# Pair schedule packed from 256 to 248 units per pass: mixed-factor steps, step-granular block placement and relocated dense rows

A Trainium2 kernel in raw Bass, reviewed for correctness before it was run.

## The reference

~~~python
import numpy as np
import jax
import jax.numpy as jnp
def _softmax(x, axis=-1):
    return jax.nn.softmax(x, axis=axis)
def _gelu(x):
    return jax.nn.gelu(x, approximate=True)
def _silu(x):
    return jax.nn.silu(x)
def _sigmoid(x):
    return jax.nn.sigmoid(x)
def _layernorm(x, axis=-1, eps=1e-05):
    m = jnp.mean(x, axis=axis, keepdims=True)
    v = jnp.var(x, axis=axis, keepdims=True)
    return (x - m) / jnp.sqrt(v + eps)
def _scatter_add(tgt, idx, src, axis=0):
    return tgt.at[idx].add(src)
def _segment_sum(src, seg, n):
    return jax.ops.segment_sum(src, seg, n)
kernel_name = 'mk_dlrm_tower_d1_rec_r8_578936'
def setup_inputs(seed: int=0):
    np.random.seed(seed)
    _w = jnp.asarray
    def _rec_inputs():
        import jax
        import jax.numpy as jnp
        _tk = jax.random.key(seed)
        dense_ctx = jax.random.normal(jax.random.fold_in(_tk, 190), (1024, 16), jnp.float32)
        ids = jnp.stack([jax.random.randint(jax.random.fold_in(_tk, 200 + f), (1024,), 0, v, jnp.int32) for f, v in enumerate([1250, 125000, 12500, 12500, 1250, 1000, 1000, 125000, 1000, 125000, 12500, 1250, 1250, 1250, 1000, 12500, 1000, 1250, 1250, 1250, 1000, 1250, 1000, 1000, 12500, 1000, 1250, 12500, 1000, 1250, 1000, 1000])], axis=1)
        tbl_0 = 0.05 * jax.random.normal(jax.random.fold_in(_tk, 500 + 0), (1250, 64), jnp.float32)
        tbl_1 = 0.05 * jax.random.normal(jax.random.fold_in(_tk, 500 + 1), (125000, 64), jnp.float32)
        tbl_2 = 0.05 * jax.random.normal(jax.random.fold_in(_tk, 500 + 2), (12500, 64), jnp.float32)
        tbl_3 = 0.05 * jax.random.normal(jax.random.fold_in(_tk, 500 + 3), (12500, 64), jnp.float32)
        tbl_4 = 0.05 * jax.random.normal(jax.random.fold_in(_tk, 500 + 4), (1250, 64), jnp.float32)
        tbl_5 = 0.05 * jax.random.normal(jax.random.fold_in(_tk, 500 + 5), (1000, 64), jnp.float32)
        tbl_6 = 0.05 * jax.random.normal(jax.random.fold_in(_tk, 500 + 6), (1000, 64), jnp.float32)
        tbl_7 = 0.05 * jax.random.normal(jax.random.fold_in(_tk, 500 + 7), (125000, 64), jnp.float32)
        tbl_8 = 0.05 * jax.random.normal(jax.random.fold_in(_tk, 500 + 8), (1000, 64), jnp.float32)
        tbl_9 = 0.05 * jax.random.normal(jax.random.fold_in(_tk, 500 + 9), (125000, 64), jnp.float32)
        tbl_10 = 0.05 * jax.random.normal(jax.random.fold_in(_tk, 500 + 10), (12500, 64), jnp.float32)
        tbl_11 = 0.05 * jax.random.normal(jax.random.fold_in(_tk, 500 + 11), (1250, 64), jnp.float32)
        tbl_12 = 0.05 * jax.random.normal(jax.random.fold_in(_tk, 500 + 12), (1250, 64), jnp.float32)
        tbl_13 = 0.05 * jax.random.normal(jax.random.fold_in(_tk, 500 + 13), (1250, 64), jnp.float32)
        tbl_14 = 0.05 * jax.random.normal(jax.random.fold_in(_tk, 500 + 14), (1000, 64), jnp.float32)
        tbl_15 = 0.05 * jax.random.normal(jax.random.fold_in(_tk, 500 + 15), (12500, 64), jnp.float32)
        tbl_16 = 0.05 * jax.random.normal(jax.random.fold_in(_tk, 500 + 16), (1000, 64), jnp.float32)
        tbl_17 = 0.05 * jax.random.normal(jax.random.fold_in(_tk, 500 + 17), (1250, 64), jnp.float32)
        tbl_18 = 0.05 * jax.random.normal(jax.random.fold_in(_tk, 500 + 18), (1250, 64), jnp.float32)
        tbl_19 = 0.05 * jax.random.normal(jax.random.fold_in(_tk, 500 + 19), (1250, 64), jnp.float32)
        tbl_20 = 0.05 * jax.random.normal(jax.random.fold_in(_tk, 500 + 20), (1000, 64), jnp.float32)
        tbl_21 = 0.05 * jax.random.normal(jax.random.fold_in(_tk, 500 + 21), (1250, 64), jnp.float32)
        tbl_22 = 0.05 * jax.random.normal(jax.random.fold_in(_tk, 500 + 22), (1000, 64), jnp.float32)
        tbl_23 = 0.05 * jax.random.normal(jax.random.fold_in(_tk, 500 + 23), (1000, 64), jnp.float32)
        tbl_24 = 0.05 * jax.random.normal(jax.random.fold_in(_tk, 500 + 24), (12500, 64), jnp.float32)
        tbl_25 = 0.05 * jax.random.normal(jax.random.fold_in(_tk, 500 + 25), (1000, 64), jnp.float32)
        tbl_26 = 0.05 * jax.random.normal(jax.random.fold_in(_tk, 500 + 26), (1250, 64), jnp.float32)
        tbl_27 = 0.05 * jax.random.normal(jax.random.fold_in(_tk, 500 + 27), (12500, 64), jnp.float32)
        tbl_28 = 0.05 * jax.random.normal(jax.random.fold_in(_tk, 500 + 28), (1000, 64), jnp.float32)
        tbl_29 = 0.05 * jax.random.normal(jax.random.fold_in(_tk, 500 + 29), (1250, 64), jnp.float32)
        tbl_30 = 0.05 * jax.random.normal(jax.random.fold_in(_tk, 500 + 30), (1000, 64), jnp.float32)
        tbl_31 = 0.05 * jax.random.normal(jax.random.fold_in(_tk, 500 + 31), (1000, 64), jnp.float32)
        _rk = jax.random.fold_in(_tk, 7)
        W_top1 = 0.0606339 * jax.random.normal(jax.random.fold_in(_tk, 801), (272, 512), jnp.float32)
        W_top2 = 0.0441942 * jax.random.normal(jax.random.fold_in(_tk, 802), (512, 256), jnp.float32)
        W_top3 = 0.0625 * jax.random.normal(jax.random.fold_in(_tk, 803), (256, 1), jnp.float32)
        b_top1 = jnp.zeros((512,), jnp.float32)
        b_top2 = jnp.zeros((256,), jnp.float32)
        return (dense_ctx, ids, tbl_0, tbl_1, tbl_2, tbl_3, tbl_4, tbl_5, tbl_6, tbl_7, tbl_8, tbl_9, tbl_10, tbl_11, tbl_12, tbl_13, tbl_14, tbl_15, tbl_16, tbl_17, tbl_18, tbl_19, tbl_20, tbl_21, tbl_22, tbl_23, tbl_24, tbl_25, tbl_26, tbl_27, tbl_28, tbl_29, tbl_30, tbl_31, W_top1, b_top1, W_top2, b_top2, W_top3)
    dense_ctx, ids, tbl_0, tbl_1, tbl_2, tbl_3, tbl_4, tbl_5, tbl_6, tbl_7, tbl_8, tbl_9, tbl_10, tbl_11, tbl_12, tbl_13, tbl_14, tbl_15, tbl_16, tbl_17, tbl_18, tbl_19, tbl_20, tbl_21, tbl_22, tbl_23, tbl_24, tbl_25, tbl_26, tbl_27, tbl_28, tbl_29, tbl_30, tbl_31, W_top1, b_top1, W_top2, b_top2, W_top3 = _rec_inputs()
    def _L0_rec_setup():
        import jax, jax.numpy as jnp
        import numpy as np
        EMB_DIM = 64
        NUM_FIELDS = 32
        NUM_PAIRS = NUM_FIELDS * (NUM_FIELDS - 1) // 2
        D1 = 256
        BATCH = 256
        key = jax.random.key(seed)
        k1, k2, k3 = jax.random.split(key, 3)
        feat_emb = jax.random.normal(k1, (BATCH, NUM_FIELDS, EMB_DIM), dtype=jnp.float32)
        lim_k = float(np.sqrt(6.0 / (EMB_DIM + EMB_DIM)))
        kernel = jax.random.uniform(k2, (EMB_DIM, NUM_PAIRS, EMB_DIM), minval=-lim_k, maxval=lim_k, dtype=jnp.float32)
        lim_w = float(np.sqrt(6.0 / (NUM_PAIRS + D1)))
        W = jax.random.uniform(k3, (D1, NUM_PAIRS), minval=-lim_w, maxval=lim_w, dtype=jnp.float32)
        b = jnp.zeros((D1,), dtype=jnp.float32)
        return {'feat_emb': feat_emb, 'kernel': kernel, 'W': W, 'b': b}
    _L0_rec_all = _L0_rec_setup()
    _L0_rec_in = {k: v for k, v in _L0_rec_all.items() if k in ('kernel', 'W', 'b')}
    del _L0_rec_all
    return {'dense_ctx': dense_ctx, 'ids': ids, 'tbl_0': tbl_0, 'tbl_1': tbl_1, 'tbl_2': tbl_2, 'tbl_3': tbl_3, 'tbl_4': tbl_4, 'tbl_5': tbl_5, 'tbl_6': tbl_6, 'tbl_7': tbl_7, 'tbl_8': tbl_8, 'tbl_9': tbl_9, 'tbl_10': tbl_10, 'tbl_11': tbl_11, 'tbl_12': tbl_12, 'tbl_13': tbl_13, 'tbl_14': tbl_14, 'tbl_15': tbl_15, 'tbl_16': tbl_16, 'tbl_17': tbl_17, 'tbl_18': tbl_18, 'tbl_19': tbl_19, 'tbl_20': tbl_20, 'tbl_21': tbl_21, 'tbl_22': tbl_22, 'tbl_23': tbl_23, 'tbl_24': tbl_24, 'tbl_25': tbl_25, 'tbl_26': tbl_26, 'tbl_27': tbl_27, 'tbl_28': tbl_28, 'tbl_29': tbl_29, 'tbl_30': tbl_30, 'tbl_31': tbl_31, 'W_top1': W_top1, 'b_top1': b_top1, 'W_top2': W_top2, 'b_top2': b_top2, 'W_top3': W_top3, 'L0_rec_kernel': _L0_rec_in['kernel'], 'L0_rec_W': _L0_rec_in['W'], 'L0_rec_b': _L0_rec_in['b']}
def reference(dense_ctx, ids, tbl_0, tbl_1, tbl_2, tbl_3, tbl_4, tbl_5, tbl_6, tbl_7, tbl_8, tbl_9, tbl_10, tbl_11, tbl_12, tbl_13, tbl_14, tbl_15, tbl_16, tbl_17, tbl_18, tbl_19, tbl_20, tbl_21, tbl_22, tbl_23, tbl_24, tbl_25, tbl_26, tbl_27, tbl_28, tbl_29, tbl_30, tbl_31, W_top1, b_top1, W_top2, b_top2, W_top3, L0_rec_kernel, L0_rec_W, L0_rec_b):
    import jax
    import jax.numpy as jnp
    def _L0_rec_ref(feat_emb, kernel, W, b):
        import jax, jax.numpy as jnp
        import numpy as np
        EMB_DIM = 64
        NUM_FIELDS = 32
        NUM_PAIRS = NUM_FIELDS * (NUM_FIELDS - 1) // 2
        D1 = 256
        BATCH = 256
        num_fields = feat_emb.shape[1]
        rows, cols = np.triu_indices(num_fields, k=1)
        p = feat_emb[:, rows, :]
        q = feat_emb[:, cols, :]
        pij = jnp.einsum('bpe,dpe,bpd->bp', p, kernel, q)
        return pij @ W.T + b
    e = jnp.stack([tbl_0[ids[:, 0]], tbl_1[ids[:, 1]], tbl_2[ids[:, 2]], tbl_3[ids[:, 3]], tbl_4[ids[:, 4]], tbl_5[ids[:, 5]], tbl_6[ids[:, 6]], tbl_7[ids[:, 7]], tbl_8[ids[:, 8]], tbl_9[ids[:, 9]], tbl_10[ids[:, 10]], tbl_11[ids[:, 11]], tbl_12[ids[:, 12]], tbl_13[ids[:, 13]], tbl_14[ids[:, 14]], tbl_15[ids[:, 15]], tbl_16[ids[:, 16]], tbl_17[ids[:, 17]], tbl_18[ids[:, 18]], tbl_19[ids[:, 19]], tbl_20[ids[:, 20]], tbl_21[ids[:, 21]], tbl_22[ids[:, 22]], tbl_23[ids[:, 23]], tbl_24[ids[:, 24]], tbl_25[ids[:, 25]], tbl_26[ids[:, 26]], tbl_27[ids[:, 27]], tbl_28[ids[:, 28]], tbl_29[ids[:, 29]], tbl_30[ids[:, 30]], tbl_31[ids[:, 31]]], axis=1)
    z = _L0_rec_ref(e, L0_rec_kernel, L0_rec_W, L0_rec_b)
    z = z.reshape(z.shape[0], -1)
    h = jnp.concatenate([z, dense_ctx], axis=1)
    h = jnp.maximum(h @ W_top1 + b_top1, 0.0)
    h = jnp.maximum(h @ W_top2 + b_top2, 0.0)
    y = h @ W_top3
    return y
_drawn_inputs = setup_inputs
def setup_inputs(seed=0):
    import zlib
    import numpy as np
    out = dict(_drawn_inputs(seed))
    spreads = {'b_top1': (0.0, 0.1), 'b_top2': (0.0, 0.1), 'L0_rec_b': (0.0, 0.1)}
    factors = {'tbl_0': 3.415,
     'tbl_1': 3.217,
     'tbl_2': 3.405,
     'tbl_3': 3.231,
     'tbl_4': 3.594,
     'tbl_5': 3.265,
     'tbl_6': 3.116,
     'tbl_7': 3.077,
     'tbl_8': 3.344,
     'tbl_9': 2.946,
     'tbl_10': 3.409,
     'tbl_11': 3.097,
     'tbl_12': 3.148,
     'tbl_13': 3.492,
     'tbl_14': 3.197,
     'tbl_15': 3.256,
     'tbl_16': 3.382,
     'tbl_17': 3.08,
     'tbl_18': 3.412,
     'tbl_19': 2.936,
     'tbl_20': 3.023,
     'tbl_21': 3.476,
     'tbl_22': 3.531,
     'tbl_23': 3.113,
     'tbl_24': 3.219,
     'tbl_25': 3.124,
     'tbl_26': 3.24,
     'tbl_27': 3.385,
     'tbl_28': 3.569,
     'tbl_29': 3.36,
     'tbl_30': 3.25,
     'tbl_31': 3.29}
    for name, (base, spread) in spreads.items():
        noise = np.random.default_rng([zlib.crc32(name.encode()), seed]).standard_normal(out[name].shape)
        drawn = base * np.exp(spread * noise) if base else spread * noise
        out[name] = jnp.asarray(drawn.astype(out[name].dtype))
    for name, factor in factors.items():
        out[name] = (out[name] * factor).astype(out[name].dtype)
    return out
~~~

## The kernel before

This version passed the check below.

~~~python
import numpy as np
import concourse.bass as bass
from concourse import mybir
from contextlib import ExitStack
F32 = mybir.dt.float32
F32R = mybir.dt.float32r
I32 = mybir.dt.int32
ALU = mybir.AluOpType
ACT = mybir.ActivationFunctionType
FIELDS, DIM, BATCH, DENSE = 32, 64, 1024, 16
P = 128
ROWS = 512
PASSES = BATCH // ROWS
BT = ROWS // P
BLOCKS = FIELDS // 2
NBLOCKS = PASSES * BLOCKS
UNITS = BLOCKS * BLOCKS
STEPS = UNITS // 2
NSTEPS = PASSES * STEPS
QUADS = STEPS // 2
NQUADS = PASSES * QUADS
CHUNK = 16
CHUNKS = UNITS // CHUNK
QUAD_UNITS = 4
KSLOTS = 8
BUFS = 3
AHEAD = 2
K_AHEAD = 3
XSLOTS = 6
EARLY = 10
Q_UNITS = 64
QUARTERS = UNITS // Q_UNITS
Q_QUADS = Q_UNITS // QUAD_UNITS
C_OUT, H1, H2 = 256, 512, 256
PAIR_ROWS = QUARTERS * P
def pass_units():
    units = []
    for n in range(BLOCKS):
        if n % 2:
            units += [(2 * n - 1, n - 1), (2 * n + 1, n)]
        for m in range(n):
            units += [(2 * n + 1, m), (2 * n, m)]
    return units
PASS_UNITS = pass_units()
def unit_pairs(unit):
    j, m = unit
    return [(i, j) if i < j else None for i in (2 * m, 2 * m + 1)]
def pij_row(w, half):
    q, v = w // Q_UNITS, w % Q_UNITS
    return P * q + 32 * (v % 4) + 2 * (v // 4) + half
FREE_ROWS = [divmod(pij_row(2 * s, 1), P) for s in range(STEPS) if unit_pairs(PASS_UNITS[2 * s])[1] is None]
assert 2 * len(FREE_ROWS) == DENSE
def quad_block(k):
    units = PASS_UNITS[QUAD_UNITS * (k % QUADS):QUAD_UNITS * (k % QUADS + 1)]
    return k // QUADS * BLOCKS + max(j // 2 for j, _ in units)
def block_places():
    first, last = {}, {}
    for k in range(NQUADS):
        for j, _ in PASS_UNITS[QUAD_UNITS * (k % QUADS):QUAD_UNITS * (k % QUADS + 1)]:
            b = k // QUADS * BLOCKS + j // 2
            first.setdefault(b, k)
            last[b] = k
    places = {1: 0}
    for b in range(AHEAD, NBLOCKS):
        places[b] = places[b - 1] + 3
        if b < BLOCKS:
            places[b] = min(places[b], max(b - 1, first[b] - 1))
        if b >= XSLOTS:
            places[b] = max(places[b], last[b - XSLOTS] + 1)
        if (places[b] + 2) % Q_QUADS <= 2:
            end = places[b] + 2 - (places[b] + 2) % Q_QUADS
            places[b] = end + 1 if end + 1 <= first[b] - 3 else end - 3
        assert places[b] <= first[b]
    return {b: places[b] for b in range(AHEAD, NBLOCKS)}
BLOCK_PLACES = block_places()
assert len(set(BLOCK_PLACES.values())) == len(BLOCK_PLACES)
BLOCK_AT = {k: b for b, k in BLOCK_PLACES.items()}
STARTUP = [("k", 0), ("k", 1), ("x", 0), ("k", 2), ("x", 1)]
CHUNK_AT = {max(CHUNK // QUAD_UNITS * (c - K_AHEAD) - 3, 0): c for c in range(K_AHEAD, CHUNKS)}
def build(nc, dense_t, ids, tables, w_pair, b_pair, w1, b1, w2, b2, w3, kraw, ident_in, sel_in, out):
    k_scratch = nc.dram_tensor("k_split", (CHUNKS, 2, 2, DIM, 1024), F32, kind="Internal").ap()
    ctx = ExitStack()
    with ctx:
        def sb(name, shape, dt=F32):
            return ctx.enter_context(nc.sbuf_tensor(name, shape, dt))
        def sem(name):
            return ctx.enter_context(nc.semaphore(name))
        xt = sb("xt", [P, NBLOCKS * ROWS])
        xr = sb("xr", [P, XSLOTS, 2, 2, ROWS], F32R)
        gathered = [sb(f"gathered{i}", [P, BT, P]) for i in range(2)]
        xsplit = [sb(f"xsplit{i}", [P, 2, ROWS], F32R) for i in range(2)]
        kslot = [sb(f"kslot{i}", [P, QUAD_UNITS, P], F32R) for i in range(KSLOTS)]
        ksplit = [sb(f"ksplit{i}", [P, 2, 1024]) for i in range(2)]
        prod = sb("prod", [P, 4, 2, ROWS])
        pij_sb = [sb(f"pij{p}", [P, QUARTERS, ROWS]) for p in range(PASSES)]
        w_eff = sb("w_eff", [P, QUARTERS, H1])
        b_eff = sb("b_eff", [P, H1 // P])
        b1_sb = sb("b1_sb", [P, H1 // P])
        bp_sb = sb("bp_sb", [P, C_OUT // P])
        ident = sb("ident", [P, P])
        sel = sb("sel", [P, 62])
        idx = sb("idx", [P, BATCH // P, FIELDS], I32)
        def part_of(start, rows, cols):
            return xt[0:rows, start:start + cols], start + cols
        second = BLOCKS * ROWS
        wp_sb, at = part_of(second, P, 2 * PAIR_ROWS)
        w1_sb, at = part_of(at, P, 2 * H1)
        wp_sb = wp_sb.rearrange("p (c n) -> p c n", c=2)
        w1_sb = w1_sb.rearrange("p (c n) -> p c n", c=2)
        assert at <= second + 4 * ROWS
        w2_sb, at = part_of(0, P, 4 * H2)
        w2_sb = w2_sb.rearrange("p (c n) -> p c n", c=4)
        w3_sb, at = part_of(at, P, 2)
        b2_sb, at = part_of(at, P, 2)
        TOWER_LOADS = 3
        h1_sb = [xt[:, second + 4 * p * ROWS:second + 4 * (p + 1) * ROWS].rearrange("p (c n) -> p c n", c=4)
                 for p in range(PASSES)]
        h2_sb = [xt[:, second + (8 + 2 * p) * ROWS:second + (10 + 2 * p) * ROWS].rearrange("p (c n) -> p c n", c=2)
                 for p in range(PASSES)]
        y_sb = ksplit[0][0:1, 0, 0:BATCH]
        t_ps = ctx.enter_context(nc.psum_tensor("t_ps", [P, BUFS, 2, ROWS], F32))
        acc = ctx.enter_context(nc.psum_tensor("acc", [P, ROWS], F32))
        tp = ctx.enter_context(nc.psum_tensor("tp", [P, ROWS], F32))
        banks = [t_ps[:, i // 2, i % 2, :] for i in range(2 * BUFS)]
        consts_in = sem("consts_in")
        idx_in = sem("idx_in")
        w_in = sem("w_in")
        block_in = [sem(f"block_in{i}") for i in range(2)]
        transposed = sem("transposed")
        x_hi_done = sem("x_hi_done")
        x_lo_done = sem("x_lo_done")
        x_odd_ready = sem("x_odd_ready")
        x_even_early = sem("x_even_early")
        x_even_ready = sem("x_even_ready")
        kraw_in = [sem(f"kraw_in{i}") for i in range(2)]
        k_hi_done = sem("k_hi_done")
        k_lo_done = sem("k_lo_done")
        k_stored = [sem(f"k_stored{i}") for i in range(2)]
        kslot_in = [sem(f"kslot_in{i}") for i in range(KSLOTS)]
        t_ready = sem("t_ready")
        prod_ready = sem("prod_ready")
        summed = sem("summed")
        pij_ready = sem("pij_ready")
        w_eff_mm = sem("w_eff_mm")
        w_eff_done = sem("w_eff_done")
        w_eff_in = sem("w_eff_in")
        dense_in = [sem(f"dense_in{p}") for p in range(PASSES)]
        tower_in = sem("tower_in")
        mm_done = sem("mm_done")
        act_done = sem("act_done")
        out_done = sem("out_done")
        block = ctx.enter_context(nc.Block())
        @block.sync
        def _(sp):
            def load_raw(c):
                sp.dma_start(ksplit[c % 2][:, 1, :], kraw[c, :, :]).then_inc(kraw_in[c % 2], 16)
            def store_split(c):
                sp.wait_ge(k_lo_done, c + 1)
                for a in range(2):
                    sp.dma_start(k_scratch[c, a, :, :, :].rearrange("s d x -> d s x"),
                                 ksplit[c % 2][64 * a:64 * a + 64, :, :]).then_inc(k_stored[c % 2], 16)
            def load_next_raw(c):
                sp.wait_ge(k_stored[c % 2], 32 * (c // 2 + 1))
                if c + 2 < CHUNKS:
                    load_raw(c + 2)
            def load_slot(k):
                c, v = k % QUADS * QUAD_UNITS // CHUNK, k * QUAD_UNITS % CHUNK
                src = k_scratch[c, v // 8, :, :, P * (v % 8):P * (v % 8 + QUAD_UNITS)]
                sp.dma_start(kslot[k % KSLOTS][:].rearrange("p u n -> p (u n)").bitcast(F32),
                             src.rearrange("s d x -> (s d) x")).then_inc(kslot_in[k % KSLOTS], 16)
            def load_dense(p):
                sp.wait_ge(pij_ready, QUARTERS * (p + 1))
                for i, (q, r) in enumerate(FREE_ROWS):
                    sp.dma_start(pij_sb[p][r:r + 33:32, q, :],
                                 dense_t[2 * i:2 * i + 2, p * ROWS:(p + 1) * ROWS]).then_inc(dense_in[p], 16)
            sp.dma_start(idx[:], ids.rearrange("(t p) f -> p t f", p=P)).then_inc(idx_in, 16)
            load_raw(0)
            load_raw(1)
            sp.dma_start(ident[:], ident_in).then_inc(consts_in, 16)
            sp.dma_start(sel[:], sel_in).then_inc(consts_in, 16)
            for dst, src in ((wp_sb, w_pair.rearrange("(c p) n -> p c n", p=P)),
                             (w1_sb, w1[0:C_OUT, :].rearrange("(c p) n -> p c n", p=P)),
                             (bp_sb[:], b_pair), (b1_sb[:], b1)):
                sp.dma_start(dst, src).then_inc(w_in, 16)
            for c in range(K_AHEAD):
                store_split(c)
                load_next_raw(c)
                if c < 2:
                    for k in range(CHUNK // QUAD_UNITS * c, CHUNK // QUAD_UNITS * (c + 1)):
                        load_slot(k)
            for k in range(NQUADS):
                if k - 3 in CHUNK_AT:
                    store_split(CHUNK_AT[k - 3])
                if k - 4 in CHUNK_AT:
                    load_next_raw(CHUNK_AT[k - 4])
                if k + KSLOTS < NQUADS:
                    sp.wait_ge(t_ready, 2 * k + 2)
                    load_slot(k + KSLOTS)
                if k == 2 * Q_QUADS:
                    sp.wait_ge(w_eff_done, 1)
                    for i, (q, r) in enumerate(FREE_ROWS):
                        sp.dma_start(w_eff[r:r + 33:32, q, :],
                                     w1[C_OUT + 2 * i:C_OUT + 2 * i + 2, :]).then_inc(w_eff_in, 16)
                if k == QUADS + 6:
                    load_dense(0)
                if k == QUADS + 4:
                    sp.wait_ge(prod_ready, STEPS)
                    for dst, src in ((w2_sb, w2.rearrange("(c p) n -> p c n", p=P)), (w3_sb, w3), (b2_sb, b2)):
                        sp.dma_start(dst, src).then_inc(tower_in, 16)
            load_dense(PASSES - 1)
            sp.wait_ge(act_done, PASSES * (4 + 2 + 1))
            sp.dma_start(out, y_sb).then_inc(out_done, 16)
            sp.wait_ge(out_done, 16)
        @block.gpsimd
        def _(pool):
            pool.wait_ge(idx_in, 16)
            for b in range(NBLOCKS):
                p, n = b // BLOCKS, b % BLOCKS
                if b >= 2:
                    pool.wait_ge(transposed, b - 1)
                for t in range(BT):
                    for half in range(2):
                        f = 2 * n + half
                        pool.indirect_dma_start(
                            out=gathered[b % 2][:, t, DIM * half:DIM * (half + 1)], out_offset=None,
                            in_=tables[f],
                            in_offset=bass.IndirectOffsetOnAxis(ap=idx[:, p * BT + t, f:f + 1], axis=0),
                        ).then_inc(block_in[b % 2], 16)
        @block.tensor
        def _(pe):
            def transpose_block(b):
                pe.wait_ge(block_in[b % 2], P * (b // 2 + 1))
                if b:
                    pe.wait_ge(x_hi_done, b)
                for t in range(BT):
                    mm = pe.transpose(tp[:, t * P:(t + 1) * P], gathered[b % 2][:, t, :], ident[:])
                mm.then_inc(transposed, 1)
            def fold_weights(quarters):
                for m in quarters:
                    for c in range(2):
                        pe.matmul(banks[m], wp_sb[:, c, P * m:P * (m + 1)], w1_sb[:, c, :],
                                  start=(c == 0), stop=(c == 1))
            def fold_bias():
                for m in range(H1 // P):
                    for c in range(2):
                        mm = pe.matmul(banks[4][:, m:m + 1], w1_sb[:, c, P * m:P * (m + 1)], bp_sb[:, c:c + 1],
                                       start=(c == 0), stop=(c == 1))
                mm.then_inc(w_eff_mm, 1)
            seen = {}
            def products(k):
                pe.wait_ge(kslot_in[k % KSLOTS], 16 * (k // KSLOTS + 1))
                for s in (2 * k, 2 * k + 1):
                    if s % 2 or s < 2 * BUFS:
                        if s >= BUFS:
                            pe.wait_ge(prod_ready, s - BUFS + 1)
                    for h in range(2):
                        w = 2 * s + h
                        j, m = PASS_UNITS[w % UNITS]
                        b = w // UNITS * BLOCKS + j // 2
                        if b > seen.get(j % 2, -1):
                            seen[j % 2] = b
                            if j % 2:
                                pe.wait_ge(x_odd_ready, b + 1)
                            elif b < EARLY:
                                pe.wait_ge(x_even_early, b + 1)
                            else:
                                pe.wait_ge(x_even_ready, b - EARLY + 1)
                        for part in range(2):
                            mm = pe.matmul(t_ps[:, s % BUFS, h, :], kslot[k % KSLOTS][:, w % QUAD_UNITS, :],
                                           xr[:, b % XSLOTS, j % 2, part, :], start=(part == 0), stop=(part == 1))
                    mm.then_inc(t_ready, 1)
            def sum_over_e(k):
                c = k % (Q_UNITS // QUAD_UNITS)
                if k and c == 0:
                    pe.wait_ge(pij_ready, k * QUAD_UNITS // Q_UNITS)
                pe.wait_ge(prod_ready, 2 * k + 2)
                for g in range(QUAD_UNITS):
                    mm = pe.matmul(acc[32 * g:32 * g + 32, :], sel[:, 30 - 2 * c:62 - 2 * c],
                                   prod[:, 2 * (k % 2) + g // 2, g % 2, :],
                                   start=(c == 0), stop=(c == Q_UNITS // QUAD_UNITS - 1))
                mm.then_inc(summed, 1)
            pe.wait_ge(consts_in, 32)
            pe.wait_ge(w_in, 64)
            fold_weights(range(0, 3))
            transpose_block(0)
            fold_weights(range(3, QUARTERS))
            fold_bias()
            transpose_block(1)
            pe.wait_ge(w_eff_done, 1)
            for k in range(NQUADS):
                if k in BLOCK_AT:
                    transpose_block(BLOCK_AT[k])
                products(k)
                if k:
                    sum_over_e(k - 1)
            sum_over_e(NQUADS - 1)
            count = [0]
            def layer_bank(terms):
                n = count[0]
                count[0] += 1
                if n >= len(banks):
                    pe.wait_ge(act_done, n - len(banks) + 1)
                for k, (w, x) in enumerate(terms):
                    mm = pe.matmul(banks[n % len(banks)], w, x, start=(k == 0), stop=(k == len(terms) - 1))
                mm.then_inc(mm_done, 1)
            pe.wait_ge(tower_in, 16 * TOWER_LOADS)
            pe.wait_ge(w_eff_in, 16 * len(FREE_ROWS))
            for p in range(PASSES):
                pe.wait_ge(pij_ready, QUARTERS * (p + 1))
                pe.wait_ge(dense_in[p], 16 * len(FREE_ROWS))
                for m in range(4):
                    layer_bank([(w_eff[:, c, P * m:P * (m + 1)], pij_sb[p][:, c, :]) for c in range(QUARTERS)])
            for p in range(PASSES):
                pe.wait_ge(act_done, 4 * p + 4)
                for m in range(2):
                    layer_bank([(w2_sb[:, c, P * m:P * (m + 1)], h1_sb[p][:, c, :]) for c in range(4)])
            pe.wait_ge(act_done, PASSES * (4 + 2))
            for c in range(2):
                for p in range(PASSES):
                    mm = pe.matmul(banks[p][32 * p:32 * p + 1, :], w3_sb[:, c:c + 1], h2_sb[p][:, c, :],
                                   start=(c == 0), stop=(c == 1))
            mm.then_inc(mm_done, 1)
        @block.vector
        def _(dve):
            def split_k(c):
                dve.wait_ge(k_hi_done, c + 1)
                nc.vector.tensor_tensor(ksplit[c % 2][:, 1, :].bitcast(F32R), ksplit[c % 2][:, 1, :],
                                        ksplit[c % 2][:, 0, :], ALU.subtract).then_inc(k_lo_done, 1)
            def split_x(b):
                dve.wait_ge(x_hi_done, b + 1)
                nc.vector.tensor_tensor(xsplit[b % 2][:, 1, :], xt[:, b * ROWS:(b + 1) * ROWS],
                                        xsplit[b % 2][:, 0, :].bitcast(F32), ALU.subtract).then_inc(x_lo_done, 1)
                if b < EARLY:
                    dve.wait_ge(x_lo_done, b + 1)
                    for half in range(2):
                        last = nc.vector.tensor_copy(xr[64 * half:64 * half + 64, b % XSLOTS, 0, :, :],
                                                     xsplit[b % 2][0:64, :, :].bitcast(F32))
                    last.then_inc(x_even_early, 1)
            def multiply(s):
                first, m0 = s // STEPS * BLOCKS, PASS_UNITS[2 * s % UNITS][1]
                m1 = PASS_UNITS[2 * s % UNITS + 1][1]
                start = (first + m0) * ROWS
                if m0 == m1:
                    x = xt[:, start:start + ROWS].unsqueeze(1).to_broadcast([P, 2, ROWS])
                else:
                    x = xt[:, start:start + 2 * ROWS].rearrange("p (h n) -> p h n", h=2)
                dve.wait_ge(t_ready, s + 1)
                if s % 2 == 0 and s >= 4:
                    dve.wait_ge(summed, s // 2 - 1)
                nc.vector.tensor_tensor(prod[:, s % 4, :, :], t_ps[:, s % BUFS, :, :], x, ALU.mult)\
                  .then_inc(prod_ready, 1)
            for kind, n in STARTUP:
                split_x(n) if kind == "x" else split_k(n)
            for k in range(NQUADS):
                b = BLOCK_AT.get(k)
                if b is not None and b < EARLY:
                    split_x(b)
                multiply(2 * k)
                multiply(2 * k + 1)
                if b is not None and b >= EARLY:
                    split_x(b)
                if k - 2 in CHUNK_AT:
                    split_k(CHUNK_AT[k - 2])
        @block.scalar
        def _(act):
            def copy(dst, src):
                return nc.scalar.activation(dst, src, ACT.Copy)
            def round_k(c):
                act.wait_ge(kraw_in[c % 2], 16 * (c // 2 + 1))
                copy(ksplit[c % 2][:, 0, :].bitcast(F32R), ksplit[c % 2][:, 1, :]).then_inc(k_hi_done, 1)
            def prepare_x(b):
                act.wait_ge(transposed, b + 1)
                if b == BLOCKS:
                    act.wait_ge(w_eff_mm, 1)
                if b - 2 in range(EARLY):
                    act.wait_ge(x_even_early, b - 1)
                copy(xsplit[b % 2][:, 0, :], tp[:])
                copy(xt[:, b * ROWS:(b + 1) * ROWS], tp[:]).then_inc(x_hi_done, 1)
                act.wait_ge(x_lo_done, b + 1)
                for f in (1, 0) if b >= EARLY else (1,):
                    for half in range(2):
                        last = copy(xr[64 * half:64 * half + 64, b % XSLOTS, f, :, :],
                                    xsplit[b % 2][64 * f:64 * f + 64, :, :].bitcast(F32))
                    last.then_inc(x_odd_ready if f else x_even_ready, 1)
            for kind, n in STARTUP:
                prepare_x(n) if kind == "x" else round_k(n)
                if (kind, n) == ("x", 0):
                    act.wait_ge(w_eff_mm, 1)
                    for m in range(QUARTERS):
                        copy(w_eff[:, m, :], banks[m])
                    for m in range(H1 // P):
                        last = nc.scalar.activation(b_eff[:, m:m + 1], banks[4][:, m:m + 1], ACT.Identity,
                                                    bias=b1_sb[:, m:m + 1])
                    last.then_inc(w_eff_done, 1)
            for k in range(NQUADS):
                if k in BLOCK_AT:
                    prepare_x(BLOCK_AT[k])
                if k in CHUNK_AT:
                    round_k(CHUNK_AT[k])
                if QUAD_UNITS * (k + 1) % Q_UNITS == 0:
                    q = QUAD_UNITS * k // Q_UNITS
                    act.wait_ge(summed, k + 1)
                    copy(pij_sb[q // QUARTERS][:, q % QUARTERS, :], acc[:]).then_inc(pij_ready, 1)
            count = [0]
            def finish(dst, bias):
                n = count[0]
                count[0] += 1
                act.wait_ge(mm_done, n + 1)
                nc.scalar.activation(dst, banks[n % len(banks)], ACT.Relu, bias=bias).then_inc(act_done, 1)
            act.wait_ge(w_eff_done, 1)
            act.wait_ge(tower_in, 16 * TOWER_LOADS)
            for p in range(PASSES):
                for m in range(4):
                    finish(h1_sb[p][:, m, :], b_eff[:, m:m + 1])
            for p in range(PASSES):
                for m in range(2):
                    finish(h2_sb[p][:, m, :], b2_sb[:, m:m + 1])
            act.wait_ge(mm_done, PASSES * (4 + 2) + 1)
            for p in range(PASSES):
                copy(y_sb[:, p * ROWS:(p + 1) * ROWS], banks[p][32 * p:32 * p + 1, :]).then_inc(act_done, 1)
def lay_out(inputs):
    a = {k: np.asarray(v) for k, v in inputs.items()}
    rows, cols = np.triu_indices(FIELDS, k=1)
    number = {(int(i), int(j)): p for p, (i, j) in enumerate(zip(rows, cols))}
    k_in, w_in = a["L0_rec_kernel"], a["L0_rec_W"]
    kraw = np.zeros((CHUNKS, 2, DIM, CHUNK // 2, 2, DIM), k_in.dtype)
    w_pair = np.zeros((C_OUT, PAIR_ROWS), w_in.dtype)
    for w, unit in enumerate(PASS_UNITS):
        c, v = w // CHUNK, w % CHUNK
        for half, pair in enumerate(unit_pairs(unit)):
            if pair is not None:
                kraw[c, v // 8, :, v % 8, half, :] = k_in[:, number[pair], :]
                w_pair[:, pij_row(w, half)] = w_in[:, number[pair]]
    sel = np.zeros((P, 62), np.float32)
    sel[0:64, 30] = 1.0
    sel[64:128, 31] = 1.0
    def columns(x):
        return np.ascontiguousarray(x.reshape(-1, P).T)
    return {
        "dense_t": np.ascontiguousarray(a["dense_ctx"].T), "ids": a["ids"],
        **{f"tbl_{f}": a[f"tbl_{f}"] for f in range(FIELDS)},
        "w_pair": w_pair, "b_pair": columns(a["L0_rec_b"]),
        "w1": a["W_top1"], "b1": columns(a["b_top1"]), "w2": a["W_top2"], "b2": columns(a["b_top2"]),
        "w3": columns(a["W_top3"]), "kraw": kraw.reshape(CHUNKS, P, 1024),
        "ident": np.eye(P, dtype=np.float32), "sel": sel,
    }
def kernel(**inputs):
    import concourse.bacc as bacc
    from concourse.bass_utils import run_bass_kernel_spmd
    arrays = {f"{k}_dram": np.ascontiguousarray(v) for k, v in lay_out(inputs).items()}
    nc = bacc.Bacc("TRN2", target_bir_lowering=False, num_devices=1)
    d = {k[:-5]: nc.dram_tensor(k, v.shape, mybir.dt.from_np(v.dtype), kind="ExternalInput").ap()
         for k, v in arrays.items()}
    out = nc.dram_tensor("y_dram", (1, BATCH), F32, kind="ExternalOutput").ap()
    build(nc, d["dense_t"], d["ids"], [d[f"tbl_{f}"] for f in range(FIELDS)], d["w_pair"], d["b_pair"], d["w1"],
          d["b1"], d["w2"], d["b2"], d["w3"], d["kraw"], d["ident"], d["sel"], out)
    r = run_bass_kernel_spmd(nc, [arrays], core_ids=[0])
    return np.asarray(r.results[0]["y_dram"]).reshape(BATCH, 1)
~~~

## The change

The 496 field pairs fill exactly 248 two-pair units, so the half-empty diagonal units are removed and each pass runs 124 steps instead of 128. Diagonal pairs of two neighbouring blocks are combined into one mixed step. Its factors come from a small `mixed` tile that the scalar engine assembles, and a pair whose moving field has the lower index uses the transposed kernel matrix. Block preparation is placed per step rather than per quad, kept away from the ends of quarters. The four rows left free in each 32-row group of the shorter last quarter hold the dense features.

~~~diff
--- before.py
+++ after.py
@@ -13,69 +13,86 @@
 PASSES = BATCH // ROWS
 BT = ROWS // P
 BLOCKS = FIELDS // 2
 NBLOCKS = PASSES * BLOCKS
-UNITS = BLOCKS * BLOCKS
+UNITS = FIELDS * (FIELDS - 1) // 4
 STEPS = UNITS // 2
 NSTEPS = PASSES * STEPS
 QUADS = STEPS // 2
 NQUADS = PASSES * QUADS
 CHUNK = 16
-CHUNKS = UNITS // CHUNK
+CHUNKS = -(-UNITS // CHUNK)
 QUAD_UNITS = 4
 KSLOTS = 8
 BUFS = 3
 AHEAD = 2
 K_AHEAD = 3
 XSLOTS = 6
 EARLY = 10
 Q_UNITS = 64
-QUARTERS = UNITS // Q_UNITS
+QUARTERS = -(-UNITS // Q_UNITS)
 Q_QUADS = Q_UNITS // QUAD_UNITS
 C_OUT, H1, H2 = 256, 512, 256
 PAIR_ROWS = QUARTERS * P
 def pass_units():
-    units = []
-    for n in range(BLOCKS):
-        if n % 2:
-            units += [(2 * n - 1, n - 1), (2 * n + 1, n)]
-        for m in range(n):
-            units += [(2 * n + 1, m), (2 * n, m)]
+    def unit(m, j):
+        return (m, j, (2 * m, 2 * m + 1))
+    units, left = [], None
+    for n in range(0, BLOCKS, 2):
+        if left:
+            units += [left, unit(n - 1, 2 * n + 1)]
+            left = unit(n - 1, 2 * n)
+        for m in range(n - 1 if left else n):
+            units += [unit(m, 2 * n + 1), unit(m, 2 * n)]
+        if left:
+            units += [left, unit(n, 2 * n + 2)]
+            left = None
+        else:
+            left = unit(n, 2 * n + 2)
+        second = [unit(m, j) for m in range(n) for j in (2 * n + 3, 2 * n + 2)]
+        units += second[:8] + [(None, 2 * n + 1, (2 * n, 2 * n + 3)), (None, 2 * n + 3, (2 * n, 2 * n + 2))]
+        units += second[8:]
     return units
 PASS_UNITS = pass_units()
-def unit_pairs(unit):
-    j, m = unit
-    return [(i, j) if i < j else None for i in (2 * m, 2 * m + 1)]
+assert len(PASS_UNITS) == UNITS
 def pij_row(w, half):
     q, v = w // Q_UNITS, w % Q_UNITS
     return P * q + 32 * (v % 4) + 2 * (v // 4) + half
-FREE_ROWS = [divmod(pij_row(2 * s, 1), P) for s in range(STEPS) if unit_pairs(PASS_UNITS[2 * s])[1] is None]
-assert 2 * len(FREE_ROWS) == DENSE
-def quad_block(k):
-    units = PASS_UNITS[QUAD_UNITS * (k % QUADS):QUAD_UNITS * (k % QUADS + 1)]
-    return k // QUADS * BLOCKS + max(j // 2 for j, _ in units)
+FREE_ROW, FREE_ROWS = 2 * (UNITS % Q_UNITS // 4), DENSE // 4
+assert FREE_ROW + FREE_ROWS == 32
+def step_units(s):
+    w = 2 * (s % STEPS)
+    return PASS_UNITS[w:w + 2], s // STEPS * BLOCKS
+MIXED_STEP = [s for s in range(NSTEPS) if step_units(s)[0][0][0] is None]
+def closes_quarter(k):
+    return k % QUADS % Q_QUADS == Q_QUADS - 1 or k % QUADS == QUADS - 1
 def block_places():
     first, last = {}, {}
-    for k in range(NQUADS):
-        for j, _ in PASS_UNITS[QUAD_UNITS * (k % QUADS):QUAD_UNITS * (k % QUADS + 1)]:
-            b = k // QUADS * BLOCKS + j // 2
-            first.setdefault(b, k)
-            last[b] = k
-    places = {1: 0}
+    for s in range(NSTEPS):
+        units, start = step_units(s)
+        for _, j, factors in units:
+            for f in (j,) + factors:
+                first.setdefault(start + f // 2, s)
+            last[start + j // 2] = s
+    places = {AHEAD - 1: -1}
     for b in range(AHEAD, NBLOCKS):
-        places[b] = places[b - 1] + 3
+        places[b] = places[b - 1] + 6
         if b < BLOCKS:
-            places[b] = min(places[b], max(b - 1, first[b] - 1))
-        if b >= XSLOTS:
-            places[b] = max(places[b], last[b - XSLOTS] + 1)
-        if (places[b] + 2) % Q_QUADS <= 2:
-            end = places[b] + 2 - (places[b] + 2) % Q_QUADS
-            places[b] = end + 1 if end + 1 <= first[b] - 3 else end - 3
-        assert places[b] <= first[b]
-    return {b: places[b] for b in range(AHEAD, NBLOCKS)}
+            places[b] = min(places[b], max(places[b - 1] + 2, first[b] - 2))
+        earliest = max(places[b - 1], last.get(b - XSLOTS, -1)) + 1
+        places[b] = max(places[b], earliest)
+        for k in range(1, NQUADS):
+            if closes_quarter(k) and 2 * k - 2 <= places[b] < 2 * k + 4:
+                if 2 * k + 4 <= first[b] - 4:
+                    places[b] = 2 * k + 4
+                elif 2 * k - 3 >= earliest:
+                    places[b] = 2 * k - 3
+        assert places[b - 1] < places[b] <= first[b], (b, places, first, last)
+    return places
 BLOCK_PLACES = block_places()
-assert len(set(BLOCK_PLACES.values())) == len(BLOCK_PLACES)
-BLOCK_AT = {k: b for b, k in BLOCK_PLACES.items()}
+BLOCK_AT = {s: b for b, s in BLOCK_PLACES.items()}
+MIXED_AT = {max(s - 4, BLOCK_PLACES.get(2 * t + 1, -1)): t for t, s in enumerate(MIXED_STEP)}
+assert len(MIXED_AT) == NBLOCKS // 2
 STARTUP = [("k", 0), ("k", 1), ("x", 0), ("k", 2), ("x", 1)]
 CHUNK_AT = {max(CHUNK // QUAD_UNITS * (c - K_AHEAD) - 3, 0): c for c in range(K_AHEAD, CHUNKS)}
 def build(nc, dense_t, ids, tables, w_pair, b_pair, w1, b1, w2, b2, w3, kraw, ident_in, sel_in, out):
     k_scratch = nc.dram_tensor("k_split", (CHUNKS, 2, 2, DIM, 1024), F32, kind="Internal").ap()
@@ -98,8 +115,9 @@
         b1_sb = sb("b1_sb", [P, H1 // P])
         bp_sb = sb("bp_sb", [P, C_OUT // P])
         ident = sb("ident", [P, P])
         sel = sb("sel", [P, 62])
+        mixed = sb("mixed", [P, 2, ROWS])
         idx = sb("idx", [P, BATCH // P, FIELDS], I32)
         def part_of(start, rows, cols):
             return xt[0:rows, start:start + cols], start + cols
         second = BLOCKS * ROWS
@@ -131,8 +149,9 @@
         x_lo_done = sem("x_lo_done")
         x_odd_ready = sem("x_odd_ready")
         x_even_early = sem("x_even_early")
         x_even_ready = sem("x_even_ready")
+        mixed_ready = sem("mixed_ready")
         kraw_in = [sem(f"kraw_in{i}") for i in range(2)]
         k_hi_done = sem("k_hi_done")
         k_lo_done = sem("k_lo_done")
         k_stored = [sem(f"k_stored{i}") for i in range(2)]
@@ -163,17 +182,19 @@
                 sp.wait_ge(k_stored[c % 2], 32 * (c // 2 + 1))
                 if c + 2 < CHUNKS:
                     load_raw(c + 2)
             def load_slot(k):
-                c, v = k % QUADS * QUAD_UNITS // CHUNK, k * QUAD_UNITS % CHUNK
+                c, v = divmod(k % QUADS * QUAD_UNITS, CHUNK)
                 src = k_scratch[c, v // 8, :, :, P * (v % 8):P * (v % 8 + QUAD_UNITS)]
                 sp.dma_start(kslot[k % KSLOTS][:].rearrange("p u n -> p (u n)").bitcast(F32),
                              src.rearrange("s d x -> (s d) x")).then_inc(kslot_in[k % KSLOTS], 16)
+            def free_rows(x, g):
+                return x[32 * g + FREE_ROW:32 * g + 32, QUARTERS - 1, :]
             def load_dense(p):
                 sp.wait_ge(pij_ready, QUARTERS * (p + 1))
-                for i, (q, r) in enumerate(FREE_ROWS):
-                    sp.dma_start(pij_sb[p][r:r + 33:32, q, :],
-                                 dense_t[2 * i:2 * i + 2, p * ROWS:(p + 1) * ROWS]).then_inc(dense_in[p], 16)
+                for g in range(4):
+                    sp.dma_start(free_rows(pij_sb[p], g), dense_t[FREE_ROWS * g:FREE_ROWS * (g + 1),
+                                                                  p * ROWS:(p + 1) * ROWS]).then_inc(dense_in[p], 16)
             sp.dma_start(idx[:], ids.rearrange("(t p) f -> p t f", p=P)).then_inc(idx_in, 16)
             load_raw(0)
             load_raw(1)
             sp.dma_start(ident[:], ident_in).then_inc(consts_in, 16)
@@ -197,11 +218,11 @@
                     sp.wait_ge(t_ready, 2 * k + 2)
                     load_slot(k + KSLOTS)
                 if k == 2 * Q_QUADS:
                     sp.wait_ge(w_eff_done, 1)
-                    for i, (q, r) in enumerate(FREE_ROWS):
-                        sp.dma_start(w_eff[r:r + 33:32, q, :],
-                                     w1[C_OUT + 2 * i:C_OUT + 2 * i + 2, :]).then_inc(w_eff_in, 16)
+                    for g in range(4):
+                        row = C_OUT + FREE_ROWS * g
+                        sp.dma_start(free_rows(w_eff, g), w1[row:row + FREE_ROWS, :]).then_inc(w_eff_in, 16)
                 if k == QUADS + 6:
                     load_dense(0)
                 if k == QUADS + 4:
                     sp.wait_ge(prod_ready, STEPS)
@@ -246,39 +267,41 @@
                         mm = pe.matmul(banks[4][:, m:m + 1], w1_sb[:, c, P * m:P * (m + 1)], bp_sb[:, c:c + 1],
                                        start=(c == 0), stop=(c == 1))
                 mm.then_inc(w_eff_mm, 1)
             seen = {}
-            def products(k):
-                pe.wait_ge(kslot_in[k % KSLOTS], 16 * (k // KSLOTS + 1))
-                for s in (2 * k, 2 * k + 1):
-                    if s % 2 or s < 2 * BUFS:
-                        if s >= BUFS:
-                            pe.wait_ge(prod_ready, s - BUFS + 1)
-                    for h in range(2):
-                        w = 2 * s + h
-                        j, m = PASS_UNITS[w % UNITS]
-                        b = w // UNITS * BLOCKS + j // 2
-                        if b > seen.get(j % 2, -1):
-                            seen[j % 2] = b
-                            if j % 2:
-                                pe.wait_ge(x_odd_ready, b + 1)
-                            elif b < EARLY:
-                                pe.wait_ge(x_even_early, b + 1)
-                            else:
-                                pe.wait_ge(x_even_ready, b - EARLY + 1)
-                        for part in range(2):
-                            mm = pe.matmul(t_ps[:, s % BUFS, h, :], kslot[k % KSLOTS][:, w % QUAD_UNITS, :],
-                                           xr[:, b % XSLOTS, j % 2, part, :], start=(part == 0), stop=(part == 1))
-                    mm.then_inc(t_ready, 1)
+            def wait_for_x(b, odd):
+                if b <= seen.get(odd, -1):
+                    return
+                seen[odd] = b
+                if odd:
+                    pe.wait_ge(x_odd_ready, b + 1)
+                elif b < EARLY:
+                    pe.wait_ge(x_even_early, b + 1)
+                else:
+                    pe.wait_ge(x_even_ready, b - EARLY + 1)
+            def products(s):
+                k = s // 2
+                if s % 2 == 0:
+                    pe.wait_ge(kslot_in[k % KSLOTS], 16 * (k // KSLOTS + 1))
+                if s >= BUFS and (s % 2 or s < 2 * BUFS):
+                    pe.wait_ge(prod_ready, s - BUFS + 1)
+                units, start = step_units(s)
+                for h, (_, j, _) in enumerate(units):
+                    wait_for_x(start + j // 2, j % 2)
+                    for part in range(2):
+                        mm = pe.matmul(t_ps[:, s % BUFS, h, :], kslot[k % KSLOTS][:, 2 * (s % 2) + h, :],
+                                       xr[:, (start + j // 2) % XSLOTS, j % 2, part, :],
+                                       start=(part == 0), stop=(part == 1))
+                mm.then_inc(t_ready, 1)
             def sum_over_e(k):
-                c = k % (Q_UNITS // QUAD_UNITS)
+                q, c = k % QUADS // Q_QUADS, k % QUADS % Q_QUADS
                 if k and c == 0:
-                    pe.wait_ge(pij_ready, k * QUAD_UNITS // Q_UNITS)
+                    pe.wait_ge(pij_ready, k // QUADS * QUARTERS + q)
                 pe.wait_ge(prod_ready, 2 * k + 2)
                 for g in range(QUAD_UNITS):
                     mm = pe.matmul(acc[32 * g:32 * g + 32, :], sel[:, 30 - 2 * c:62 - 2 * c],
                                    prod[:, 2 * (k % 2) + g // 2, g % 2, :],
-                                   start=(c == 0), stop=(c == Q_UNITS // QUAD_UNITS - 1))
+                                   start=(c == 0), stop=closes_quarter(k))
                 mm.then_inc(summed, 1)
             pe.wait_ge(consts_in, 32)
             pe.wait_ge(w_in, 64)
             fold_weights(range(0, 3))
@@ -287,11 +310,12 @@
             fold_bias()
             transpose_block(1)
             pe.wait_ge(w_eff_done, 1)
             for k in range(NQUADS):
-                if k in BLOCK_AT:
-                    transpose_block(BLOCK_AT[k])
-                products(k)
+                for s in (2 * k, 2 * k + 1):
+                    if s in BLOCK_AT:
+                        transpose_block(BLOCK_AT[s])
+                    products(s)
                 if k:
                     sum_over_e(k - 1)
             sum_over_e(NQUADS - 1)
             count = [0]
@@ -303,12 +327,12 @@
                 for k, (w, x) in enumerate(terms):
                     mm = pe.matmul(banks[n % len(banks)], w, x, start=(k == 0), stop=(k == len(terms) - 1))
                 mm.then_inc(mm_done, 1)
             pe.wait_ge(tower_in, 16 * TOWER_LOADS)
-            pe.wait_ge(w_eff_in, 16 * len(FREE_ROWS))
+            pe.wait_ge(w_eff_in, 16 * 4)
             for p in range(PASSES):
                 pe.wait_ge(pij_ready, QUARTERS * (p + 1))
-                pe.wait_ge(dense_in[p], 16 * len(FREE_ROWS))
+                pe.wait_ge(dense_in[p], 16 * 4)
                 for m in range(4):
                     layer_bank([(w_eff[:, c, P * m:P * (m + 1)], pij_sb[p][:, c, :]) for c in range(QUARTERS)])
             for p in range(PASSES):
                 pe.wait_ge(act_done, 4 * p + 4)
@@ -336,30 +360,32 @@
                         last = nc.vector.tensor_copy(xr[64 * half:64 * half + 64, b % XSLOTS, 0, :, :],
                                                      xsplit[b % 2][0:64, :, :].bitcast(F32))
                     last.then_inc(x_even_early, 1)
             def multiply(s):
-                first, m0 = s // STEPS * BLOCKS, PASS_UNITS[2 * s % UNITS][1]
-                m1 = PASS_UNITS[2 * s % UNITS + 1][1]
-                start = (first + m0) * ROWS
-                if m0 == m1:
+                ((m0, _, _), (m1, _, _)), first = step_units(s)
+                if m0 is None:
+                    dve.wait_ge(mixed_ready, MIXED_STEP.index(s) + 1)
+                    x = mixed[:]
+                elif m0 == m1:
+                    start = (first + m0) * ROWS
                     x = xt[:, start:start + ROWS].unsqueeze(1).to_broadcast([P, 2, ROWS])
                 else:
-                    x = xt[:, start:start + 2 * ROWS].rearrange("p (h n) -> p h n", h=2)
+                    x = xt[:, (first + m0) * ROWS:(first + 2 * m1 - m0) * ROWS]
+                    x = x.rearrange("p (h n) -> p h n", h=2)[:, :, 0:ROWS]
                 dve.wait_ge(t_ready, s + 1)
                 if s % 2 == 0 and s >= 4:
                     dve.wait_ge(summed, s // 2 - 1)
                 nc.vector.tensor_tensor(prod[:, s % 4, :, :], t_ps[:, s % BUFS, :, :], x, ALU.mult)\
                   .then_inc(prod_ready, 1)
             for kind, n in STARTUP:
                 split_x(n) if kind == "x" else split_k(n)
             for k in range(NQUADS):
-                b = BLOCK_AT.get(k)
-                if b is not None and b < EARLY:
-                    split_x(b)
-                multiply(2 * k)
-                multiply(2 * k + 1)
-                if b is not None and b >= EARLY:
-                    split_x(b)
+                for s in (2 * k, 2 * k + 1):
+                    if BLOCK_AT.get(s, NBLOCKS) < EARLY:
+                        split_x(BLOCK_AT[s])
+                    multiply(s)
+                    if BLOCK_AT.get(s - 1, -1) >= EARLY:
+                        split_x(BLOCK_AT[s - 1])
                 if k - 2 in CHUNK_AT:
                     split_k(CHUNK_AT[k - 2])
         @block.scalar
         def _(act):
@@ -381,8 +407,15 @@
                     for half in range(2):
                         last = copy(xr[64 * half:64 * half + 64, b % XSLOTS, f, :, :],
                                     xsplit[b % 2][64 * f:64 * f + 64, :, :].bitcast(F32))
                     last.then_inc(x_odd_ready if f else x_even_ready, 1)
+            def mix(t):
+                if t:
+                    act.wait_ge(prod_ready, MIXED_STEP[t - 1] + 1)
+                first, second = (xt[:, b * ROWS:(b + 1) * ROWS] for b in (2 * t, 2 * t + 1))
+                copy(mixed[0:DIM, :, :], first[0:DIM, :].unsqueeze(1).to_broadcast([DIM, 2, ROWS]))
+                copy(mixed[DIM:P, 0, :], second[DIM:P, :])
+                copy(mixed[DIM:P, 1, :], second[0:DIM, :]).then_inc(mixed_ready, 1)
             for kind, n in STARTUP:
                 prepare_x(n) if kind == "x" else round_k(n)
                 if (kind, n) == ("x", 0):
                     act.wait_ge(w_eff_mm, 1)
@@ -391,17 +424,20 @@
                     for m in range(H1 // P):
                         last = nc.scalar.activation(b_eff[:, m:m + 1], banks[4][:, m:m + 1], ACT.Identity,
                                                     bias=b1_sb[:, m:m + 1])
                     last.then_inc(w_eff_done, 1)
+            mix(0)
             for k in range(NQUADS):
-                if k in BLOCK_AT:
-                    prepare_x(BLOCK_AT[k])
+                for s in (2 * k, 2 * k + 1):
+                    if s in BLOCK_AT:
+                        prepare_x(BLOCK_AT[s])
+                    if s in MIXED_AT:
+                        mix(MIXED_AT[s])
                 if k in CHUNK_AT:
                     round_k(CHUNK_AT[k])
-                if QUAD_UNITS * (k + 1) % Q_UNITS == 0:
-                    q = QUAD_UNITS * k // Q_UNITS
+                if closes_quarter(k):
                     act.wait_ge(summed, k + 1)
-                    copy(pij_sb[q // QUARTERS][:, q % QUARTERS, :], acc[:]).then_inc(pij_ready, 1)
+                    copy(pij_sb[k // QUADS][:, k % QUADS // Q_QUADS, :], acc[:]).then_inc(pij_ready, 1)
             count = [0]
             def finish(dst, bias):
                 n = count[0]
                 count[0] += 1
@@ -424,14 +460,15 @@
     number = {(int(i), int(j)): p for p, (i, j) in enumerate(zip(rows, cols))}
     k_in, w_in = a["L0_rec_kernel"], a["L0_rec_W"]
     kraw = np.zeros((CHUNKS, 2, DIM, CHUNK // 2, 2, DIM), k_in.dtype)
     w_pair = np.zeros((C_OUT, PAIR_ROWS), w_in.dtype)
-    for w, unit in enumerate(PASS_UNITS):
+    for w, (_, j, factors) in enumerate(PASS_UNITS):
         c, v = w // CHUNK, w % CHUNK
-        for half, pair in enumerate(unit_pairs(unit)):
-            if pair is not None:
-                kraw[c, v // 8, :, v % 8, half, :] = k_in[:, number[pair], :]
-                w_pair[:, pij_row(w, half)] = w_in[:, number[pair]]
+        for half, i in enumerate(factors):
+            n = number[min(i, j), max(i, j)]
+            k_pair = k_in[:, n, :]
+            kraw[c, v // 8, :, v % 8, half, :] = k_pair if i < j else k_pair.T
+            w_pair[:, pij_row(w, half)] = w_in[:, n]
     sel = np.zeros((P, 62), np.float32)
     sel[0:64, 30] = 1.0
     sel[64:128, 31] = 1.0
     def columns(x):
~~~

## The check

The check is the build for the chip, then a run in the instruction-level simulator with its race detector on. The run must end, and the outputs must be finite and agree with the reference within bounds. The ways it can end:

A. it passes
B. a data race: two accesses to the same memory (SBUF, PSUM or DRAM) that nothing orders, a PSUM bank conflict among them
C. a semaphore race: a wait that different increments can meet, or an increment or clear that is not ordered with a wait and can change what the wait sees
D. deadlock or hang: instructions wait on each other for ever, whether the build finds the cycle, the simulator stops, or the run times out
E. NaN or inf turns up in an output or on the way
F. wrong values: finite, but they differ from the reference by more than the check allows
G. a read of memory that was never written or still holds another tile's data, or an access out of bounds
H. the build refuses the kernel: no space, an operand or instruction that the hardware rules do not allow, or a check of the builder such as low-precision accumulation
I. the chip stops the program with an error

## The review, before the run

**Unit list.** `pass_units` yields 2+12+18+28+34+44+50+60 = 248 units, and every group has even length. Mixed steps fall at 0, 6, 15, 27, 42, 62, 85, 113, and again 124 later. For fields 0 to 3, the mixed step gives (0,1), (1,3), (0,3), (2,3), and `left` gives (0,2), (1,2). All six pairs appear once. Steps with different `m` always have `m1 = m0 + 1`, so the `xt` slice is exactly `2*ROWS` wide.

**Transposed kernels.** For `i > j` the moving operand carries the index e and the output carries d. The stationary block must therefore be [e, d], and `k_pair.T` is that.

**Placement.** Worked by hand, blocks 2 to 31 sit at 1, 3, 5, 9, 14, 20, 26, 34, 40, 46, 52, 58, 66, 72, 78, 84, 90, 98, 114, 126, 132, 138, 144, 150, 158, 164, 170, 176, 182, 190. Every assertion holds. `MIXED_AT` has sixteen distinct keys: -1, 3, 11, 23, 38, 58, 81, 109, 120, 126, 135, 147, 162, 182, 205, 233. Key -1 is the explicit `mix(0)`.

**`mixed` tile.** ACT writes it and DVE reads it.
- Read after write: `dve.wait_ge(mixed_ready, MIXED_STEP.index(s) + 1)`.
- Reuse: `act.wait_ge(prod_ready, MIXED_STEP[t - 1] + 1)`.
- `mix` reads `xt` written by ACT itself. `prepare_x` has `act.wait_ge(x_lo_done, b + 1)` after its `xt` copy, and DVE signals that only after `x_hi_done`, so the writes have landed.
- The three copies match the factors (2n, 2n+3) and (2n, 2n+2).

**Deadlock, the least trusted place.** A block with `b >= EARLY` is split only after `multiply(place + 1)`, so its first use must be at least place+2. The assertion requires only `places[b] <= first[b]`. The actual gaps are wide: block 10 has 40 against 47, block 21 has 126 against 135, block 22 has 132 against 140.

Blocks 17, 23 and 25, at 84, 138 and 150, make ACT wait for a mixed multiply at 85, 139 and 151. Their `mix` calls at 81, 135 and 147 come earlier in ACT's stream, so there is no cycle. Blocks 2 and 3 are placed at their first use, but early blocks are split before `multiply(s)`, which needs only earlier products.

**Quarter ends.** They fall at quads 15, 31, 47, 61 and the same +62. ACT waits for `summed`, which needs two further steps of products. At quad 61 those are steps 124 and 125, using blocks 16 to 18, prepared by place 90. `mix(8)` at 120 precedes that wait. `sum_over_e(62)` waits for `pij_ready` 4, signalled after quad 61.

**`xr` slots.** Each place is after `last[b - 6]`: block 20 at 114 against 113, block 21 at 126 against 123. PE order plus `transposed` covers the reuse.

**PSUM.** `t_ps` reuse still has `prod_ready >= s-2`. For even `s` from 6 this comes from the preceding `sum_over_e`. `acc` and `tp` keep `pij_ready` and `x_hi_done`. The last quarter has 14 quads, and `stop=closes_quarter(k)` matches that.

**Kernel slots.** `divmod(k % QUADS * QUAD_UNITS, CHUNK)` restarts properly at quad 62. Chunk 15 is half used, but zero-filled and fully written. Chunk 15 is waited for at iteration 49; its slots load at 52 and 53.

**Dense rows.** v//4 reaches 13, so rows 28 to 31 of each group are free. Four DMAs give 64, matching `16 * 4`. `w_eff` and `pij_sb` use the same rows, and the old contents are written zeros.

**`xt` overlay.** SP loads `w2` after `prod_ready` 124. That covers the `mix` reads of blocks 0 to 2 through `mixed_ready` and the multiply.

**Space.** About 206,600 bytes per partition, including 4,096 for `mixed`. The Trainium skill's SBUF page gives about 208 KiB usable (212,992), so it fits.

**Numerics.** The high/low split is unchanged and `mixed` is an fp32 copy.

Chances: A 0.90, B 0.03, C 0.01, D 0.02, E 0.003, F 0.02, G 0.005, H 0.01, I 0.002.

Forecast: A

## The result

The version passed the check.

## An earlier try

An earlier version of this change gave wrong values:

~~~text
output 0 (1024, 1): relative error 5.296e-01 (under 2e-2 is asked for); farthest at (542, 0): 0.29765021800994873 for -0.08932793885469437
~~~

From that version to this one:

~~~diff
--- before.py
+++ after.py
@@ -43,14 +43,14 @@
             left = unit(n - 1, 2 * n)
         for m in range(n - 1 if left else n):
             units += [unit(m, 2 * n + 1), unit(m, 2 * n)]
-        for m in range(n):
-            units += [unit(m, 2 * n + 3), unit(m, 2 * n + 2)]
         if left:
             units += [left, unit(n, 2 * n + 2)]
             left = None
         else:
             left = unit(n, 2 * n + 2)
-        units += [(None, 2 * n + 1, (2 * n, 2 * n + 3)), (None, 2 * n + 3, (2 * n, 2 * n + 2))]
+        second = [unit(m, j) for m in range(n) for j in (2 * n + 3, 2 * n + 2)]
+        units += second[:8] + [(None, 2 * n + 1, (2 * n, 2 * n + 3)), (None, 2 * n + 3, (2 * n, 2 * n + 2))]
+        units += second[8:]
     return units
 PASS_UNITS = pass_units()
 assert len(PASS_UNITS) == UNITS
@@ -82,7 +82,7 @@
         places[b] = max(places[b], earliest)
         for k in range(1, NQUADS):
             if closes_quarter(k) and 2 * k - 2 <= places[b] < 2 * k + 4:
-                if 2 * k + 4 <= first[b] - 6:
+                if 2 * k + 4 <= first[b] - 4:
                     places[b] = 2 * k + 4
                 elif 2 * k - 3 >= earliest:
                     places[b] = 2 * k - 3
@@ -183,7 +183,7 @@
                 if c + 2 < CHUNKS:
                     load_raw(c + 2)
             def load_slot(k):
-                c, v = k % QUADS * QUAD_UNITS // CHUNK, k * QUAD_UNITS % CHUNK
+                c, v = divmod(k % QUADS * QUAD_UNITS, CHUNK)
                 src = k_scratch[c, v // 8, :, :, P * (v % 8):P * (v % 8 + QUAD_UNITS)]
                 sp.dma_start(kslot[k % KSLOTS][:].rearrange("p u n -> p (u n)").bitcast(F32),
                              src.rearrange("s d x -> (s d) x")).then_inc(kslot_in[k % KSLOTS], 16)
~~~

## Why

The change shortens a pass from 64 quads to 62. The first question is therefore which index expressions had relied on a pass being a whole number of chunks and quarters.

**Kernel slots.** `c, v = divmod(k % QUADS * QUAD_UNITS, CHUNK)` takes both chunk and offset from the quad's place in its own pass. The earlier try took the offset as `k * QUAD_UNITS % CHUNK`.
- With 64 quads the two forms agree, because 64 × 4 = 256 and 256 % 16 = 0.
- With 62 quads, 248 % 16 = 8. Every quad of the second pass then read the other half of its chunk. Quad 62 took units 8 to 11 in place of 0 to 3.
- Quads 122 and 123 got offsets 8 and 12 in chunk 15, whose second half is zero fill.

The message reports neither a race nor an unwritten read. By reading, the first pass was right and the second, batch rows 512 to 1023, was wrong. The printed worst element, `(542, 0)`, lies in that range.

**Accumulation counters.** The same slip was open in `sum_over_e`. The new line is `q, c = k % QUADS // Q_QUADS, k % QUADS % Q_QUADS`. The previous form, `k % 16`, would have given 14 at quad 62, so the second pass would not have opened its group with `start=(c == 0)` there. The matching `pe.wait_ge(pij_ready, k // QUADS * QUARTERS + q)` gives 4 at quad 62, which is the count after four quarters.

**Free rows.** The last quarter has 56 units, so `v // 4` stops at 13 and rows 28 to 31 of each 32-row group receive only zeros. The dense rows and the `w1` rows both go through `free_rows`, so they meet in the same order. Four transfers match `16 * 4`.

**The `mixed` tile.** ACT writes and DVE reads.
- DVE holds `dve.wait_ge(mixed_ready, MIXED_STEP.index(s) + 1)`.
- ACT holds `act.wait_ge(prod_ready, MIXED_STEP[t - 1] + 1)` before overwriting.
- The `xt` blocks it reads were finished earlier in ACT's stream, with `x_lo_done` waited for after them.

With the second wait, ACT cannot replace factors still being multiplied.

**Waits that could close a circle.** In ACT's stream the wait `act.wait_ge(summed, k + 1)` stands at the end of quad k. In PE's stream the matching `sum_over_e(k)` stands after steps 2k+2 and 2k+3. A block prepared after ACT's wait but needed by one of those two steps would hang both engines. `block_places` keeps places out of 2k-2 to 2k+3 where it can. Worked by hand, blocks near quad 61 stand at 114 and 126, and steps 124 and 125 need only blocks 16 to 18.

A block from `EARLY` on is split by DVE only after `multiply(place + 1)`, so its first use must be at least place + 2. The assertion asks only `<= first[b]`. The present numbers leave room, such as 40 against 47 for block 10, but no line enforces it.

**What is not settled.** Three edits separate the earlier try from this version. The unit order also feeds `lay_out`, and the earlier order also kept step partners adjacent. By reading, that edit and the placement threshold move timing, not values. Neither was run apart from the `load_slot` edit, and no timing is shown.

## On a chip

No chip run is shown. In `mix` a single `.then_inc(mixed_ready, 1)` on the last copy stands for all three writes. The Trainium skill's PSUM page calls ScalarE's queue strict FIFO and says an engine-attached update fires on that instruction's completion; that the two earlier copies have landed by then is left for a run on a chip.

## The review in hindsight

The forecast was right. The deciding step was the line "`divmod(k % QUADS * QUAD_UNITS, CHUNK)` restarts properly at quad 62." That expression is where the earlier try computed `k * QUAD_UNITS % CHUNK`, and the restart separates a correct second pass from one fed by the wrong half of each chunk.

The review states this without the number that makes it matter, 248 % 16 = 8, and without saying that the old form was safe at 64 quads because 64 × 4 is a multiple of 16. It also checks `stop=closes_quarter(k)` for the 14-quad quarter, but does not mention that `c` in `sum_over_e` had to restart in the same way.

It gave "the least trusted place" to deadlock. That rested on a real weakness: the assertion is looser than the DVE order needs, and the review answered it with the actual places and, for three blocks, the first uses. The accounts of the `mixed` tile, the 64 counts of the dense loads and the SBUF total also agree with the code.

## What to carry to other kernels

When a trip count per pass changes, list every `%` and `//` on the global counter and evaluate each at the first trip of the second pass. An expression that must give a position inside the pass, but skips the reduction by the pass length, agrees with that position throughout a later pass only if the units before that pass are a multiple of the modulus; otherwise it can give finite wrong values in the later pass, as the earlier try did. A ring index such as `k % KSLOTS` is a different case: it runs on across passes on purpose. The position of the worst element, here a row of the second pass, fits such a fault but does not prove it.
